# A change to a kernel

A Trainium2 kernel in Tile. Each change is traced through the code before it is run; then its result is given, and at the end why.

## The inputs

From the reference program:

~~~python
kernel_name = 'mk_conv_preact_d4_conv_nchw192_60f436'
~~~

The reference program's inputs, by name, type and shape:

~~~text
x: float32 [8, 192, 56, 56]
L0_conv_filt_w: float32 [192, 200]
L1_conv_ln_gamma: float32 [192]
L1_conv_ln_beta: float32 [192]
L1_conv_in_proj_W: float32 [1024, 64]
L1_conv_conv_W: float32 [512, 4]
L1_conv_conv_b: float32 [512]
L1_conv_x_proj_W: float32 [36, 512]
L1_conv_dt_proj_W: float32 [512, 4]
L1_conv_dt_proj_b: float32 [512]
L1_conv_A_log: float32 [512, 16]
L1_conv_D: float32 [512]
L1_conv_out_proj_W: float32 [64, 512]
L1_conv_proj_W: float32 [192, 192]
L1_conv_proj_b: float32 [192]
L1_conv_skip_scale: float32 [1]
L2_conv_proj_w: float32 [192, 192]
L2_conv_proj_b: float32 [192]
L2_conv_in_proj_w: float32 [768, 192]
L2_conv_conv_w: float32 [384, 4]
L2_conv_conv_b: float32 [384]
L2_conv_xproj_w: float32 [44, 384]
L2_conv_dtproj_w: float32 [384, 12]
L2_conv_dtproj_b: float32 [384]
L2_conv_A_log: float32 [384, 16]
L2_conv_Dp: float32 [384]
L2_conv_out_w: float32 [192, 384]
L3_conv_W_in: float32 [192, 768]
L3_conv_conv_w: float32 [384, 4]
L3_conv_conv_b: float32 [384]
L3_conv_W_x: float32 [44, 384]
L3_conv_W_dt: float32 [384, 12]
L3_conv_b_dt: float32 [384]
L3_conv_A_log: float32 [384, 16]
L3_conv_D: float32 [384]
L3_conv_W_out: float32 [192, 384]
~~~

## The kernel

This version passes the check below. Parts that the changes do not touch are left out, as marked.

~~~python
import math
from contextlib import ExitStack
import numpy as np
import concourse.bass as bass
import concourse.tile as tile
from concourse import mybir
from concourse._compat import with_exitstack
F32 = mybir.dt.float32
BF16 = mybir.dt.bfloat16
AF = mybir.ActivationFunctionType
ALU = mybir.AluOpType
NB, CH, HH, WW = 8, 192, 56, 56
L = HH * WW
NS = 16
CP = 96
NCT = 2
RC = 8
T = RC * WW
NCH = L // T
KK = 5
PADW = WW + KK - 1
EXP_SET = "natural_log_exp_and_others"
IMAGES = range(NB)
NR = NQ = 4
PSUM = bass.MemoryType.PSUM
DRAM = bass.MemoryType.DRAM
class Layer:
    pass
class Step:
    def __init__(self, matmuls, rest, left, cost=None, block=False):
        self.matmuls, self.rest, self.left, self.block = matmuls, rest, left, block
        self.cost = cost if cost is not None else 1.0 if matmuls else 0.3
        self.closes = block
        self.settles = False
def pause(cost=1.0):
    return Step(None, lambda: None, 9, cost)
def settle(cost=2.0):
    step = Step(None, lambda: None, 0, cost)
    step.settles = True
    return step
def flushed(cost=1.0):
    return Step(None, lambda: None, 0, cost)
class Steps:
    def __init__(self):
        self.pending = []
    def flush(self, left=0):
        while len(self.pending) > left:
            self.pending.pop(0)()
    def run(self, steps):
        for step in steps:
            self.flush(step.left)
            if step.matmuls is None:
                step.rest()
            else:
                step.matmuls()
                self.pending.append(step.rest)
@with_exitstack
def conv_mamba_stack(ctx: ExitStack, tc: tile.TileContext, a, out):
    nc = tc.nc
    cst = ctx.enter_context(tc.tile_pool(name="cst", bufs=1))
    xpool = ctx.enter_context(tc.tile_pool(name="xpool", bufs=1))
    dram = ctx.enter_context(tc.tile_pool(name="dram", bufs=1, space=DRAM))
    banks = Layer()
    n_const = [0]
    def const(shape, src=None, eng=None, dt=F32):
        n_const[0] += 1
        t = cst.tile(shape, dt, tag=f"k{n_const[0]}", name=f"k{n_const[0]}")
        if src is not None:
            (eng or nc.sync).dma_start(out=t, in_=src)
        return t
    def mm_tile():
        return banks.mm.tile([128, 512], F32, tag="mm", name="mm")
    def scan_banks(stack):
        banks.mm = stack.enter_context(tc.tile_pool(name="ps_m", bufs=2, space=PSUM))
        banks.y = stack.enter_context(tc.tile_pool(name="ps_y", bufs=1, space=PSUM))
        banks.b = stack.enter_context(tc.tile_pool(name="ps_b", bufs=1, space=PSUM))
        da = stack.enter_context(tc.tile_pool(name="ps_da", bufs=1, space=PSUM))
        banks.da = []
        for i in range(2):
            t = da.tile([128, 1024], F32, tag=f"da{i}", name=f"da{i}")
            nc.vector.memset(t[:, 63:64], 0.0)
            nc.vector.memset(t[:, 512:513], 0.0)
            banks.da.append(t)
    ident = const([128, 128], a["ident"])
    gavg = const([CP, CP], a["gavg"])
    lavg = const([CP, CP], a["lavg"])
    filt = const([CP, NCT, 2, 128])
    nc.vector.memset(filt, 0.0)
    by_tap = a["L0_filt"].rearrange("(t p) f -> p t f", p=CP)
    for k in range(KK):
        nc.sync.dma_start(out=filt[:, :, k // 4, 32 * (k % 4) : 32 * (k % 4) + 32], in_=by_tap[:, :, 40 * k : 40 * k + 32])
        for c0 in (32, 64) if k == 4 else (32 + 32 * (k // 2),):
            c1 = c0 + 16 if k == 4 else c0 + 8 * (k % 2)
            nc.sync.dma_start(out=filt[:, :, 1, c1 : c1 + 8], in_=by_tap[:, :, 40 * k + 32 : 40 * k + 40])
    eps = const([128, 1])
    nc.vector.memset(eps, 1e-5)
    zeros = const([128, 128])
    nc.vector.memset(zeros, 0.0)
    fold = const([128, 32])
    nc.vector.tensor_reduce(fold, ident.rearrange("p (e n) -> p e n", n=4), mybir.AxisListType.X, ALU.add)
    def per_channel(name, p):
        return a[name].rearrange("(t p) -> p t", p=p)
    pick_b = const([96, NQ, 128], dt=BF16)
    nc.vector.memset(pick_b, 0.0)
    for i in range(3):
        nc.vector.tensor_copy(
            pick_b[32 * i : 32 * i + NS].rearrange("k q (e n) -> k q e n", n=4),
            ident[:NS, :NS].rearrange("k (n q) -> k q n", q=NQ).unsqueeze(2).to_broadcast([NS, NQ, 32, 4]),
        )
    minus = const([96, 2, NS], dt=BF16)
    nc.vector.memset(minus, 0.0)
    for m in range(2):
        for i in range(m + 1):
            nc.vector.tensor_scalar_mul(minus[32 * i : 32 * i + NS, m, :], ident[:NS, :NS], -1.0)
    parts = [const([96, T], dt=BF16) for _ in range(2)]
    for t in parts:
        nc.vector.memset(t, 0.0)
    def ssm_weights(pre, nd, rank, twice):
        w = Layer()
        w.pre, w.nd, w.rank = pre, nd, rank
        w.convb = const([128, nd], per_channel(pre + "conv_b", 128), nc.scalar)
        w.dtb = const([128, nd], per_channel(pre + "dt_b", 128), nc.scalar)
        if twice:
            nc.vector.tensor_add(w.dtb, w.dtb, w.dtb)
        w.convw = const([128, nd, 4], a[pre + "conv_w"].rearrange("(j p) k -> p j k", p=128))
        w.dvec = const([128, nd], per_channel(pre + "D", 128))
        w.neg_a = const([128, nd * NR, NQ])
        nc.sync.dma_start(out=w.neg_a, in_=a[pre + "A_log"].rearrange("(g e) (n q) -> (e n) g q", e=32, q=NQ))
        nc.scalar.activation(w.neg_a, w.neg_a, AF.Exp)
        nc.vector.tensor_scalar_mul(w.neg_a, w.neg_a, -1.0)
        return w
    nc.scalar.preload_act_table_set(EXP_SET)
    w1 = ssm_weights("L1_", 4, 4, False)
    w2 = ssm_weights("L2_", 3, 12, False)
    w3 = ssm_weights("L3_", 3, 12, True)
    w1.projb = const([CP, NCT], per_channel("L1_proj_b", CP))
    w2.projb = const([CP, NCT], per_channel("L2_proj_b", CP))
    g96 = const([CP, NCT], per_channel("L1_gamma", CP))
    b96 = const([CP, NCT], per_channel("L1_beta", CP))
    g64 = const([64, 3], per_channel("L1_gamma", 64))
    b64 = const([64, 3], per_channel("L1_beta", 64))
    skip = const([64, 1], a["L1_skip"].partition_broadcast(64))
    skip_d = const([64, 64])
    nc.vector.tensor_scalar_mul(skip_d, ident[:64, :64], skip[:, 0:1])
    w1.inconv = const([128, 2, 512])
    with tc.tile_pool(name="setup", bufs=1) as pool:
        inw = pool.tile([128, 512], F32, tag="inw", name="inw")
        taps = pool.tile([128, 512, 4], F32, tag="taps", name="taps")
        for h in range(2):
            nc.sync.dma_start(out=inw[64 * h : 64 * h + 64], in_=a["L1_in_proj"][:, :512])
        nc.scalar.dma_start(out=taps, in_=a["L1_conv_w"].partition_broadcast(128))
        for h in range(2):
            s = slice(64 * h, 64 * h + 64)
            for k in range(2):
                nc.vector.tensor_mul(w1.inconv[s, k, :], inw[s, :], taps[s, :, 3 - 2 * k - h])
    w1.inz = const([64, 512], a["L1_in_proj"][:, 512:])
    def merge_embedding(pool, w):
        w.inb = pool.tile([128, 2 * w.nd], F32, tag="w_inb", name="w_inb")
        with ExitStack() as stack:
            tmp = stack.enter_context(tc.tile_pool(name="merge", bufs=1))
            proj = tmp.tile([CP, NCT, CH], F32, tag="proj", name="proj")
            nc.sync.dma_start(out=proj, in_=a["L2_proj"].rearrange("(t p) o -> p t o", p=CP))
            turned = tmp.tile([CP, NCT, CH], F32, tag="turned", name="turned")
            for t in range(NCT):
                pm = mm_tile()
                for k in range(NCT):
                    nc.tensor.matmul(
                        pm[:CP, k * CP : (k + 1) * CP], lhsT=proj[:, k, t * CP : (t + 1) * CP], rhs=ident[:CP, :CP],
                        start=True, stop=True,
                    )
                nc.vector.tensor_copy(turned[:, t, :], pm[:CP, :CH])
            for m in range(2 * w.nd):
                pm = mm_tile()
                for t in range(NCT):
                    nc.tensor.matmul(
                        pm[:, :1], lhsT=w.inw[:, t, m * 128 : (m + 1) * 128], rhs=w.projb[:, t : t + 1],
                        start=(t == 0), stop=(t == NCT - 1),
                    )
                nc.vector.tensor_copy(w.inb[:, m : m + 1], pm[:, :1])
            for h in range(2):
                s = slice(h * 384, (h + 1) * 384)
                pms = [mm_tile() for k in range(NCT)]
                for k in range(NCT):
                    for t in range(NCT):
                        nc.tensor.matmul(
                            pms[k][:CP, :384], lhsT=turned[:, t, k * CP : (k + 1) * CP], rhs=w.inw[:, t, s],
                            start=(t == 0), stop=(t == NCT - 1),
                        )
                for k in range(NCT):
                    nc.vector.tensor_copy(w.inw[:, k, s], pms[k][:CP, :384])
    def load_weights(pool, w):
        pre, nd = w.pre, w.nd
        def load(tag, shape, src, eng=nc.sync):
            t = pool.tile(shape, F32, tag=tag, name=tag)
            eng.dma_start(out=t, in_=src)
            return t
        w.xproj = pool.tile([128, nd, w.rank + 2 * NS], F32, tag="w_x", name="w_x")
        xproj = a[pre + "x_proj"].rearrange("(j p) m -> p j m", p=128)
        nc.sync.dma_start(out=w.xproj[:, :, : 2 * NS], in_=xproj[:, :, w.rank :])
        nc.sync.dma_start(out=w.xproj[:, :, 2 * NS :], in_=xproj[:, :, : w.rank])
        w.dtw = pool.tile([2 * NS + w.rank, nd * 128], F32, tag="w_dt", name="w_dt")
        nc.vector.memset(w.dtw[: 2 * NS], 0.0)
        nc.sync.dma_start(out=w.dtw[2 * NS :], in_=a[pre + "dt_proj"])
        if nd == 4:
            w.inb = None
            w.outw = load("w_out", [128, 4, 64], a[pre + "out_proj"].rearrange("(j p) m -> p j m", p=128))
            w.projw = load("w_proj", [64, 3, CH], a[pre + "proj"].rearrange("(i p) o -> p i o", p=64))
        else:
            w.inw = load("w_in", [CP, NCT, 768], a[pre + "in_proj"].rearrange("(t p) m -> p t m", p=CP))
            w.inb = None
            if pre == "L2_":
                merge_embedding(pool, w)
            w.outw = load("w_out", [128, 3, CH], a[pre + "out_proj"].rearrange("(j p) m -> p j m", p=128))
            w.convd = pool.tile([128, nd, 4, 128], F32, tag="w_conv", name="w_conv")
            for j in range(nd):
                for k in range(4):
                    nc.vector.tensor_scalar_mul(w.convd[:, j, k, :], ident, w.convw[:, j, k : k + 1])
        w.dd = pool.tile([128, nd, 128], F32, tag="w_d", name="w_d")
        for j in range(nd):
            nc.vector.tensor_scalar_mul(w.dd[:, j, :], ident, w.dvec[:, j : j + 1])
    norms = [[const([CP, 2, NCT]) for _ in IMAGES] for _ in range(4)]
    stream = [
        [[dram.tile([CP, NCT, T], F32, tag=f"x{layer}_{b}_{c}", name="stream") for c in range(NCH)] for b in IMAGES]
        for layer in range(3)
    ]
    def image(dram_ap, b, c):
        return dram_ap[b, :, c * T : (c + 1) * T].rearrange("(t p) s -> p t s", p=CP)
    def new_stats():
        return xpool.tile([CP, NCT, NCH, 6], F32, tag="stats", name="stats", bufs=3)
    def add_stats(stats, c, xc):
        for t in range(NCT):
            nc.vector.bn_stats(stats[:, t, c, :], xc[:, t, :])
    def group_norm_steps(stats, res):
        st = {}
        def mean():
            st["mv"] = mv = xpool.tile([CP, NCT, 2], F32, tag="gn_mv", name="gn_mv", bufs=2)
            for t in range(NCT):
                nc.vector.bn_aggr(mv[:, t, :], stats[:, t, :, :].rearrange("p c s -> p (c s)"))
            st["ps"] = mm_tile()
            nc.tensor.matmul(st["ps"][:CP, :NCT], lhsT=gavg, rhs=mv[:, :, 0], start=True, stop=True)
        def spread_of_means():
            mv = st["mv"]
            nc.vector.tensor_copy(res[:, 0, :], st["ps"][:CP, :NCT])
            st["d"] = d = xpool.tile([CP, NCT], F32, tag="gn_d", name="gn_d", bufs=2)
            nc.vector.tensor_sub(d, mv[:, :, 0], res[:, 0, :])
            nc.vector.tensor_mul(d, d, d)
            nc.vector.tensor_add(d, d, mv[:, :, 1])
        def var():
            st["ps"] = mm_tile()
            nc.tensor.matmul(st["ps"][:CP, :NCT], lhsT=gavg, rhs=st["d"], start=True, stop=True)
        def rstd():
            nc.scalar.activation(st["d"], st["ps"][:CP, :NCT], AF.Ln, bias=eps[:CP, :])
            nc.scalar.activation(res[:, 1, :], st["d"], AF.Exp, scale=-0.5)
            nc.vector.scalar_tensor_tensor(res[:, 0, :], res[:, 0, :], -1.0, res[:, 1, :], ALU.mult, ALU.mult)
        return [Step(mean, spread_of_means, 0), Step(var, rstd, 0)]
    def normalize(dst, src, gn, t):
        nc.scalar.activation(dst, src, AF.Identity, bias=gn[:, 0, t : t + 1], scale=gn[:, 1, t : t + 1])
    def involution(pool):
        heads = pool.tile([128, 32, 24], BF16, tag="heads", name="heads")
        four = pool.tile([128, 6, 4, 32], BF16, tag="four", name="four")
        for g in range(4):
            s = slice(32 * g, 32 * g + 32)
            nc.vector.tensor_copy(heads[s], ident[s, s].unsqueeze(2).to_broadcast([32, 32, 24]))
        for l in range(4):
            nc.vector.tensor_copy(
                four[:, :, l, :], heads[:, 8 * l : 8 * l + 8, :].rearrange("k h g -> k (h g)").rearrange("k (j e) -> k j e", e=32)
            )
        add_taps = pool.tile([128, 32], F32, tag="add_taps", name="add_taps")
        nc.vector.tensor_reduce(add_taps, ident.rearrange("p (l e) -> p e l", e=32), mybir.AxisListType.X, ALU.add)
        xpads = [pool.tile([CP, NCT, PADW, PADW], F32, tag=f"xpad{i}", name="xpad") for i in range(2)]
        for xpad in xpads:
# ... lines 272 to 286 left out
        def load(b, c):
            xt[b, c] = pool.tile([CP, NCT, T], F32, tag=f"x{c}", name=f"x{c}", bufs=1 if c < 2 else 2)
            nc.sync.dma_start(out=xt[b, c], in_=image(a["x"], b, c))
        def pad(b, c):
            for t in range(NCT):
                normalize(
                    xpads[b % 2][:, t, 2 + c * RC : 2 + (c + 1) * RC, 2 : WW + 2],
                    xt[b, c][:, t, :].rearrange("p (h w) -> p h w", w=WW), norms[0][b], t,
                )
        def shift(b, c):
            n = (RC + KK - 2) * PADW + WW
            shifted[b, c] = x4 = pool.tile([128, 6, (RC + KK - 1) * PADW], F32, tag="shifted", name="shifted", bufs=2)
            flat = xpads[b % 2].rearrange("p t h w -> p t (h w)")
            for l in range(4):
                for jj in range(3):
                    i0 = c * RC * PADW + l
                    nc.sync.dma_start(
                        out=x4[32 * l : 32 * l + 32, jj : jj + 4 : 3, :n], in_=flat[32 * jj : 32 * jj + 32, :, i0 : i0 + n]
                    )
        def filter_rows(b, c, m):
            r0 = c * RC
            if m == 0:
                filters[b, c] = pool.tile([128, 2, 3, T], BF16, tag="parts", name="parts", bufs=2)
            pf = mm_tile()
            for t in range(NCT):
                nc.tensor.matmul(
                    pf[:, :T], lhsT=filt[:, t, m, :], rhs=xpads[b % 2][:, t, r0 + 2 : r0 + 2 + RC, 2 : WW + 2],
                    start=(t == 0), stop=(t == NCT - 1),
                )
            left[m] = pool.tile([128, T], F32, tag="fsb", name="fsb", bufs=2)
            nc.scalar.copy(filters[b, c][:, m, 0, :], pf[:, :T])
            nc.scalar.copy(left[m], pf[:, :T])
        def split_filters(b, c, m):
            parts = filters[b, c]
            nc.gpsimd.tensor_sub(left[m], left[m], parts[:, m, 0, :])
            nc.scalar.copy(parts[:, m, 1, :], left[m])
            nc.gpsimd.tensor_sub(parts[:, m, 2, :], left[m], parts[:, m, 1, :])
        left = {}
        def spread_filters(b, c, items):
            rows = []
            for item in items:
                kind, k, i = item
                fb = fbs[item] = mm_tile()
                if kind == "four":
                    m, g, p, sel = k // 4, k % 4, 128, lambda s, i=i: four[s, i].rearrange("k l e -> k (l e)")
                else:
                    m, g, p = 1, 2 - (i if k == 4 else k < 2), CP
                    h = 16 + 4 * i if k == 4 else 8 * (k % 2) + 4 * i
                    sel = lambda s, h=h: heads[s, h : h + 4, :].rearrange("k h g -> k (h g)")
                rows.append((fb[:p, :T], sel(slice(32 * g, 32 * g + 32)), filters[b, c][32 * g : 32 * g + 32, m]))
            for p in range(3):
                for fb, sel, parts in rows:
                    nc.tensor.matmul(fb, lhsT=sel, rhs=parts[:, p, :], start=(p == 0), stop=(p == 2))
        def multiply(b, c, items):
            r0 = c * RC
            for item in items:
                kind, k, i = item
                if kind == "four":
                    prod = pool.tile([128, T], F32, tag="prod4" if k == 4 else "prod", name="prod", bufs=6 if k == 4 else 7)
                    x = shifted[b, c][:, i, :].rearrange("p (h w) -> p h w", w=PADW)[:, k : k + RC, :WW]
                else:
                    prod = pool.tile([CP, T], F32, tag="one", name="one", bufs=4)
# ... lines 349 to 359 left out
        def add_up():
# ... lines 361 to 366 left out
            if (b, c) not in sums:
                sums[b, c] = [banks.y.tile([128, 512], F32, tag=f"y{t}", name="y_inv") for t in range(NCT)], {}
            ys, count = sums[b, c]
            for e in group:
                j = e[2][2]
                count[j] = count.get(j, 0) + 1
                nc.tensor.matmul(
                    ys[j // 3][32 * (j % 3) : 32 * (j % 3) + 32, :T], lhsT=add_taps, rhs=e[3],
                    start=(count[j] == 1), stop=(count[j] == KK),
                )
                todo.remove(e)
        def finish(b, c):
            assert all(n == KK for n in sums[b, c][1].values())
            for t in range(NCT):
                y = pool.tile([CP, T], F32, tag="one", name="one", bufs=4)
                nc.scalar.copy(y, sums[b, c][0][t][:CP, :T])
                nc.gpsimd.tensor_add(xt[b, c][:, t, :], xt[b, c][:, t, :], y)
        def leave(b, c):
            if c == 0:
                stats_out[b] = new_stats()
            add_stats(stats_out[b], c, xt[b, c])
            nc.sync.dma_start(out=stream[0][b][c], in_=xt[b, c])
        def entry_stats(b, c):
            if c == 0:
                stats_in[b] = new_stats()
            add_stats(stats_in[b], c, xt[b, c])
# ... lines 393 to 448 left out
    def layer_norm_steps(pool, t, p, nk, gam, bet):
        st = {}
        def average(src):
            st["ps"] = mm_tile()
            for i in range(nk):
                nc.tensor.matmul(
                    st["ps"][:p, :T], lhsT=lavg[:p, :p], rhs=src()[:, i, :], start=(i == 0), stop=(i == nk - 1)
                )
        def center():
            v, pm = t(), st["ps"]
            nc.vector.tensor_sub(v, v, pm[:p, :T].unsqueeze(1).to_broadcast([p, nk, T]))
            st["sq"] = pool.tile([CP, 3, T], F32, tag="sq", name="sq")[:p, :nk, :]
            nc.scalar.activation(st["sq"], v, AF.Square)
        def rstd():
            pv = st["ps"]
            nc.scalar.activation(pv[:p, :T], pv[:p, :T], AF.Ln, bias=eps[:p, :])
            nc.scalar.activation(pv[:p, :T], pv[:p, :T], AF.Exp, scale=-0.5)
        def scale():
            v, pv = t(), st["ps"]
            nc.vector.tensor_mul(v, v, pv[:p, :T].unsqueeze(1).to_broadcast([p, nk, T]))
        def affine():
            v = t()
            for i in range(nk):
                nc.scalar.activation(v[:, i, :], v[:, i, :], AF.Identity, bias=bet[:, i : i + 1], scale=gam[:, i : i + 1])
        return [
            Step(lambda: average(t), center, 0, nk), flushed(), pause(1.5),
            Step(lambda: average(lambda: st["sq"]), rstd, 0, nk), flushed(), pause(),
            Step(None, scale, 0), pause(1.5), Step(None, affine, 0), pause(),
        ]
    def table_block(ops):
        ops()
        nc.scalar.preload_act_table_set(EXP_SET)
    def with_gates(ops, u):
        def all_ops():
            ops()
            if u is not None:
                nc.scalar.activation(u.zs, u.zs, AF.Silu)
        table_block(all_ops)
    def project_steps(pool, w, u, conv_mm, conv_cost, running=None, meanwhile=()):
        nd, rank = w.nd, w.rank
        nk = rank + 2 * NS
        def conv(j):
            if j == 0:
                u.xc = pool.tile([128, nd, T], F32, tag="xc", name="xc", bufs=2)
            u.cps[j] = conv_mm(j)
        def conv_out(j):
            nc.scalar.activation(u.xc[:, j, :], u.cps[j][:, :T], AF.Identity, bias=w.convb[:, j : j + 1])
        def silu():
            with_gates(lambda: nc.scalar.activation(u.xc, u.xc, AF.Silu), running)
        def xproj():
            u.ps = mm_tile()
            for j in range(nd):
                nc.tensor.matmul(u.ps[:nk, :T], lhsT=w.xproj[:, j, :], rhs=u.xc[:, j, :], start=(j == 0), stop=(j == nd - 1))
        def xproj_out():
            u.dbl = pool.tile([44, T], F32, tag="dbl", name="dbl", bufs=2)
            nc.scalar.copy(u.dbl[:nk, :], u.ps[:nk, :T])
            nc.scalar.copy(u.parts[:NS, :], u.ps[:NS, :T])
        def left_of_b(m):
            u.left[m] = mm_tile()
            rows = NS if m == 0 else 96
            nc.tensor.matmul(u.left[m][:NS, :T], lhsT=ident[:NS, :NS], rhs=u.dbl[:NS, :], start=True, stop=False)
            nc.tensor.matmul(u.left[m][:NS, :T], lhsT=minus[:rows, m, :], rhs=u.parts[:rows, :], start=False, stop=True)
        def part_of_b(m):
            p0 = 32 * m + 32
            nc.scalar.copy(u.parts[p0 : p0 + NS, :], u.left[m][:NS, :T])
        def rows_out():
            u.bc = dram.tile([NS, 2, T], F32, tag="bc", name="bc", bufs=3)
            for c in range(2):
                nc.sync.dma_start(out=u.bc[:, c, :], in_=u.dbl[c * NS : c * NS + NS, :])
        def row_in(c, q):
            u.rows[c, q] = pool.tile([128, T], F32, tag=f"rows{c}", name="rows", bufs=4)
            by_n = u.bc.rearrange("(n q) c t -> n q c t", q=NQ)[:, q, c]
            nc.sync.dma_start(out=u.rows[c, q], in_=by_n.unsqueeze(0).to_broadcast([32, 4, T]))
        u.rows, u.row_in = {}, row_in
        def delta(j):
            u.dps[j] = mm_tile()
            nc.tensor.matmul(u.dps[j][:, :T], lhsT=w.dtw[:, j * 128 : (j + 1) * 128], rhs=u.dbl[:nk, :], start=True, stop=True)
        def delta_out(j):
            if j == 0:
                u.dt = pool.tile([128, nd, 2, T], F32, tag="dt", name="dt")
            nc.scalar.activation(u.dt[:, j, 0, :], u.dps[j][:, :T], AF.Identity, bias=w.dtb[:, j : j + 1])
        def softplus():
            table_block(lambda: nc.scalar.activation(u.dt[:, :, 0, :], u.dt[:, :, 0, :], AF.Softplus))
        def x_again(j):
            u.xps[j] = mm_tile()
            nc.tensor.matmul(u.xps[j][:, :T], lhsT=ident, rhs=u.xc[:, j, :], start=True, stop=True)
        def dtx(j):
            nc.vector.tensor_mul(u.dt[:, j, 1, :], u.dt[:, j, 0, :], u.xps[j][:, :T])
        def store(j):
            u.ops[j] = dram.tile([128, 2, T], F32, tag="ops", name="ops", bufs=8)
            nc.sync.dma_start(out=u.ops[j], in_=u.dt[:, j])
        u.ops, u.cps, u.dps, u.xps, u.left = {}, {}, {}, {}, {}
        deltas = [Step(lambda j=j: delta(j), lambda j=j: delta_out(j), 1) for j in range(nd)]
        stores = [Step(lambda j=j: x_again(j), lambda j=j: dtx(j), 1 if j > 1 else 9) for j in range(nd)]
        return (
            [Step(lambda j=j: conv(j), lambda j=j: conv_out(j), 1, conv_cost) for j in range(nd)]
            + [settle()], [Step(None, silu, 0, 0.3, block=True), *meanwhile] + [Step(xproj, xproj_out, 9, nd)] * (nd == 3),
            [Step(xproj, xproj_out, 0, nd)] * (nd == 4),
            [Step(None, lambda: None, 2, 3.5)] * (nd == 3) + [Step(lambda: left_of_b(0), lambda: part_of_b(0), 0, 1.3)] + deltas[:1] + [Step(None, rows_out, 2)] + deltas[1:2]
            + [Step(lambda: left_of_b(1), lambda: part_of_b(1), 1, 1.3)] + deltas[2:]
            + [settle()], [Step(None, softplus, 0, 0.3, block=True)] + stores[:2],
            [Step(None, lambda: store(0), 0)] + stores[2:3] + [Step(None, lambda: store(1), 1)]
            + stores[3:] + [Step(None, lambda j=j: store(j), nd - 1 - j) for j in range(2, nd)]
        )
    def evict(w, dst, src, m):
        if w.inb is None:
            nc.scalar.copy(dst, src)
        else:
            nc.scalar.activation(dst, src, AF.Identity, bias=w.inb[:, m : m + 1])
    def gate_steps(pool, w, u, z_mm, z_cost):
        zps = {}
        def gate(j):
            zps[j] = z_mm(j)
        def gate_out(j):
            if j == 0:
                u.zs = pool.tile([128, w.nd, T], F32, tag="zs", name="zs", bufs=2)
            evict(w, u.zs[:, j, :], zps[j][:, :T], w.nd + j)
        return [Step(lambda j=j: gate(j), lambda j=j: gate_out(j), 1, z_cost) for j in range(w.nd)] + [pause(0.5)]
    def ssm_layer(pool, w, jobs, n_slots):
        nd = w.nd
# ... lines 569 to 571 left out
        def pool_units(i):
            if nd == 4:
                last = i + 1 == len(jobs)
                if jobs[i][0] == 0:
                    return {1, 3, 5, 7, 9, 11, 13, 15} if last else {1, 3, 6, 7, 10, 11, 13, 15}
                return {1, 3, 7, 9, 11, 13, 15} | ({5} if last else set())
            return {1, 3, 7, 9, 11} | ({6} if i + 1 == len(jobs) else set())
# ... lines 579 to 581 left out
        for s in range(n_slots):
            carry.append(pool.tile([128, nd, NQ, NR], F32, tag=f"carry{s}", name="carry"))
        reps, brow, uhg, ys = {}, {}, {}, {}
        def load_ops(g):
            i, j = groups[g]
            reps[g] = t = pool.tile([128, NR, 2, T], F32, tag="rep", name="rep", bufs=2)
            for r in range(NR):
                src = us[i].ops[j][32 * r : 32 * r + 32].rearrange("e c t -> e (c t)")
                nc.sync.dma_start(
                    out=t[:, r].rearrange("p c t -> p (c t)"), in_=src.unsqueeze(1).to_broadcast([32, 4, 2 * T])
                )
        def spread_b(k):
            if k in by_pool or k in brow:
                return
            i, j, q = units[k]
            brow[k] = banks.b.tile([128, 512], F32, tag="b", name="b")
            nc.tensor.matmul(brow[k][:, :T], lhsT=pick_b[:, q, :], rhs=us[i].parts, start=True, stop=True)
        def spread_next_b(done):
            n = len(brow)
            if n < len(by_vector) and by_vector[n - 1] <= done:
                spread_b(by_vector[n])
        def decays(k, h):
            i, j, q = units[k]
            t = banks.da[h]
            for r in range(2):
                nc.scalar.activation(
                    t[:, 64 + 449 * r : 512 + 449 * r], reps[k // NQ][:, 2 * h + r, 0, :], AF.Exp, scale=w.neg_a[:, j * NR + 2 * h + r, q : q + 1]
                )
        def inputs_begin(k):
            i, j, q = units[k]
            uhg[k] = pool.tile([128, NR, T + 1], F32, tag="uhg", name="uhg", bufs=9)
            before = zeros[:, :NR] if jobs[i][1] else carry[jobs[i][0]][:, j, q, :]
            nc.scalar.copy(uhg[k][:, :, 0:1], before.unsqueeze(2))
        by_pool = {i * per_job + m for i in range(len(jobs)) for m in pool_units(i)}
        by_vector = [k for k in range(len(units)) if k not in by_pool]
        multiplied = set()
        def inputs_by_pool(k):
            if k not in by_pool:
                return
            i, j, q = units[k]
            b = us[i].rows[0, q].unsqueeze(1).to_broadcast([128, NR, T])
            nc.gpsimd.tensor_mul(uhg[k][:, :, 1:], reps[k // NQ][:, :, 1, :], b)
        def inputs_by_vector(k):
            if k in by_pool or k in multiplied:
                return
            multiplied.add(k)
            b = brow[k][:, :T].unsqueeze(1).to_broadcast([128, NR, T])
            nc.vector.tensor_mul(uhg[k][:, :, 1:], reps[k // NQ][:, :, 1, :], b)
        def scan(k, h):
            v = uhg[k][:, 2 * h : 2 * h + 2, :].rearrange("p r t -> p (r t)")
            nc.vector.tensor_tensor_scan(v, banks.da[h][:, 63:961], v, 0.0, ALU.mult, ALU.add)
        def keep(k):
            i, j, q = units[k]
            nc.scalar.copy(carry[jobs[i][0]][:, j, q, :].unsqueeze(2), uhg[k][:, :, T:])
        def readout(k):
            i, j, q = units[k]
            v = uhg[k][:, :, 1:]
            nc.gpsimd.tensor_mul(v, v, us[i].rows[1, q].unsqueeze(1).to_broadcast([128, NR, T]))
        def reduce(k):
            i, j, q = units[k]
            if q == 0:
                ys[k // NQ] = banks.y.tile([128, 512], F32, tag="y", name="y")
                nc.tensor.matmul(ys[k // NQ][:, :T], lhsT=w.dd[:, j, :], rhs=us[i].xc[:, j, :], start=True, stop=False)
            y = ys[k // NQ]
            for r in range(NR):
                nc.tensor.matmul(y[32 * r : 32 * r + 32, :T], lhsT=fold, rhs=uhg[k][:, r, 1:], start=False, stop=(q == NQ - 1))
        def nothing(k, n):
            if k >= 0 and units[k][2] < NQ - 1:
                for _ in range(n):
                    nc.tensor.matmul(
                        ys[k // NQ][:, : nd * 112], lhsT=zeros, rhs=w.dd.rearrange("p j e -> p (j e)")[:, : nd * 112],
                        start=False, stop=False,
                    )
        def load_of(steps):
            return sum(st.cost for st in steps if st.matmuls)
        def gated(g):
            i, j = groups[g]
            nc.vector.tensor_mul(us[i].zs[:, j, :], us[i].zs[:, j, :], ys[g][:, :T])
        n_places = 2 * per_job
        def bounds(job):
            silu = 8 if nd == 3 else 6
            softplus = silu + (6 if nd == 3 else 8 if job[0] == 1 else 12)
            copies = silu + (4 if nd == 4 else 2)
            return (0, silu), (silu, silu + 2), (silu + 2, copies), (copies, softplus), (softplus, softplus + 1), (softplus + 2, softplus + 4), (softplus + 4, n_places)
        def places(*stretches):
            plan = [[] for _ in range(n_places)]
            for steps, first, end in stretches:
                todo, debt = list(steps), 0.0
                for p in range(first, end):
                    room, closed = (sum(st.cost for st in todo) + debt) / (end - p) - debt, False
                    while todo and (room > 1e-6 and not closed or p == end - 1):
                        if (todo[0].block if p % 2 else todo[0].settles) and p < end - 1:
# ... lines 674 to 697 left out
        decays(0, 1)
        tail = (lambda: None), [], []
        n_units = len(units)
        def load_when_free(k):
            g = len(reps)
            if g < len(groups) and k >= NQ * g - NQ - 1 and groups[g][1] in us[groups[g][0]].ops:
                load_ops(g)
        for k, (i, j, q) in enumerate(units):
            m = k % per_job
            if m == 0:
# ... lines 708 to 713 left out
                else:
                    gates = Step(None, lambda: with_gates(lambda: None, us[i]), 0, 0.3, block=True)
                    plan = places(([gates], 4, 6), (outs + rest, 8, n_places))
                plan[3][:0] = [Step(None, fetch, 2, 0.0)]
            if i + 1 < len(jobs) and m - (per_job - NQ) in pool_rows:
                us[i + 1].row_in(0, m - (per_job - NQ))
# ... lines 720 to 776 left out
    class Chunks:
        def __init__(self, pool, layer):
            self.pool, self.layer = pool, layer
            self.all = []
            for b in IMAGES:
                for c in range(NCH):
                    ck = Layer()
                    ck.b, ck.c, ck.place = b, c, len(self.all)
                    self.all.append(ck)
        def fetch(self, ck):
            ck.x = self.pool.tile([CP, NCT, T], F32, tag="xg", name="xg")
            nc.sync.dma_start(out=ck.x, in_=stream[self.layer - 1][ck.b][ck.c])
        def normalized(self, ck, tag, bufs):
            if ck.place == 0:
                self.fetch(ck)
            v = self.pool.tile([CP, NCT, T], F32, tag=tag, name=tag, bufs=bufs) if tag else ck.x
            for t in range(NCT):
                normalize(v[:, t, :], ck.x[:, t, :], norms[self.layer][ck.b], t)
            return v
        def fetch_next(self, ck):
            if ck.place + 1 < len(self.all):
                self.fetch(self.all[ck.place + 1])
        def fetch_again(self, ck):
            ck.x = self.pool.tile([CP, NCT, T], F32, tag="xr", name="xr")
            nc.sync.dma_start(out=ck.x, in_=stream[self.layer - 1][ck.b][ck.c])
        def leave_steps(self, ck):
            def leave():
                if self.layer == 3:
                    nc.sync.dma_start(out=image(out, ck.b, ck.c), in_=ck.x)
                else:
                    nc.sync.dma_start(out=stream[self.layer][ck.b][ck.c], in_=ck.x)
                    if ck.c == 0:
                        ck.stats = new_stats()
                    else:
                        ck.stats = self.all[ck.place - 1].stats
                    add_stats(ck.stats, ck.c, ck.x)
            def late(k):
                if not made:
                    made.extend(group_norm_steps(ck.stats, norms[self.layer + 1][ck.b]))
                return made[k]
            made = []
            steps = [Step(None, leave, 0)]
            if self.layer < 3 and ck.c == NCH - 1:
                for k in range(2):
                    steps += [Step(lambda k=k: late(k).matmuls(), lambda k=k: late(k).rest(), 0), pause(0.5)]
            return steps
    def mamba_jobs(pool, w):
        jobs = []
        chunks = Chunks(pool, 1)
        cks = chunks.all
        for ck in cks:
            c = ck.c
            def norm(c=c, ck=ck):
                def gnorm():
                    ck.xn = chunks.normalized(ck, None, 1)
                def slices():
                    xn = ck.xn
                    xs = pool.tile([128, 3, T + 3], F32, tag="xs", name="xs", bufs=2)
                    ck.xs = xs
                    if c == 0:
                        nc.gpsimd.memset(xs[:64, :, 0:2], 0.0)
                        nc.gpsimd.memset(xs[64:, :, 0:3], 0.0)
                    else:
                        before = cks[ck.place - 1].xs
                        nc.scalar.copy(xs[:64, :, 0:2], before[:64, :, T : T + 2])
                        nc.scalar.copy(xs[64:, :, 0:3], before[64:, :, T : T + 3])
                    for h in range(2):
                        for p0, p1, i, src in ((0, 64, 0, xn[0:64, 0, :]), (0, 32, 1, xn[64:96, 0, :]),
                                               (32, 64, 1, xn[0:32, 1, :]), (0, 64, 2, xn[32:96, 1, :])):
                            nc.sync.dma_start(out=xs[64 * h + p0 : 64 * h + p1, i, 2 + h : T + 2 + h], in_=src)
                return (
                    [Step(None, gnorm, 2)] + layer_norm_steps(pool, lambda: ck.xn, CP, NCT, g96, b96)
                    + [Step(None, slices, 2)]
                )
            ck.norm = norm
            def finish(c=c, ck=ck):
                pps = {}
                def proj(t):
                    pps[t] = mm_tile()
                    for i in range(3):
                        nc.tensor.matmul(
                            pps[t][:CP, :T], lhsT=w.projw[:, i, t * CP : (t + 1) * CP], rhs=ck.y[:, i, :],
                            start=(i == 0), stop=(i == 2),
                        )
                def add(t):
                    nc.vector.scalar_tensor_tensor(
                        ck.x[:, t, :], pps[t][:CP, :T], w.projb[:, t : t + 1], ck.x[:, t, :], ALU.add, ALU.add
                    )
                return layer_norm_steps(pool, lambda: ck.y, 64, 3, g64, b64) + [
                    Step(lambda t=t: proj(t), lambda t=t: add(t), 1, 3) for t in range(NCT)
                ] + [pause()] + chunks.leave_steps(ck)
            for i in range(3):
                def prepare(u, *beside, i=i, ck=ck, norm=norm):
                    def conv_mm(j):
                        pm = mm_tile()
                        for k in range(2):
                            nc.tensor.matmul(
                                pm[:, :T], lhsT=w.inconv[:, k, j * 128 : (j + 1) * 128],
                                rhs=ck.xs[:, i, 2 - 2 * k : 2 - 2 * k + T], start=(k == 0), stop=(k == 1),
                            )
                        return pm
                    convs, *others, stores = project_steps(pool, w, u, conv_mm, 2, *beside)
                    if i == 0:
                        stores = stores + [Step(None, lambda: chunks.fetch_next(ck), 2)]
                        if ck.place == 0:
                            convs = norm() + convs
                    return convs, *others, stores
                def gates(u, i=i, ck=ck):
                    normed = cks[ck.place + 1].norm() if i == 2 and ck.place + 1 < len(cks) else []
                    def z_mm(j):
                        pm = mm_tile()
                        nc.tensor.matmul(
                            pm[:, :T], lhsT=w.inz[:, j * 128 : (j + 1) * 128], rhs=ck.xs[:64, i, 2 : T + 2], start=True, stop=True
                        )
                        return pm
                    return normed + gate_steps(pool, w, u, z_mm, 1)
                def after(u, i=i, ck=ck, finish=finish):
                    def out_proj():
                        u.ps = mm_tile()
                        nc.tensor.matmul(u.ps[:64, :T], lhsT=skip_d, rhs=ck.xs[:64, i, 2 : T + 2], start=True, stop=False)
                        for j in range(4):
                            nc.tensor.matmul(u.ps[:64, :T], lhsT=w.outw[:, j, :], rhs=u.zs[:, j, :], start=False, stop=(j == 3))
                    def leave():
                        if i == 0:
                            ck.y = pool.tile([64, 3, T], F32, tag="y", name="y")
                        nc.scalar.copy(ck.y[:, i, :], u.ps[:64, :T])
                    def fetch():
                        if i == 2:
                            chunks.fetch_again(ck)
                    return fetch, [Step(out_proj, leave, 1, 5)], finish() if i == 2 else []
                jobs.append((i, c == 0, prepare, gates, after))
        return jobs
    def dense_jobs(pool, w, layer):
        jobs = []
        chunks = Chunks(pool, layer)
        cks = chunks.all
        for ck in cks:
            c = ck.c
            def in_mm(m, ck=ck):
                pm = mm_tile()
                for k in range(NCT):
                    nc.tensor.matmul(
                        pm[:, :T], lhsT=w.inw[:, k, m * 128 : (m + 1) * 128], rhs=ck.v[:, k, :],
                        start=(k == 0), stop=(k == NCT - 1),
                    )
                return pm
            def norm(ck=ck):
                def gnorm():
                    ck.v = chunks.normalized(ck, "v", 2)
                return [Step(None, gnorm, 2), Step(None, lambda: chunks.fetch_next(ck), 2)]
            ck.norm = norm
            def prepare(u, *beside, c=c, ck=ck, in_mm=in_mm):
                xps = {}
                def xin(j):
                    xps[j] = in_mm(j)
                def xin_out(j):
                    if j == 0:
                        ck.xin = pool.tile([128, w.nd, T + 3], F32, tag="xin", name="xin", bufs=2)
                        if c == 0:
                            nc.gpsimd.memset(ck.xin[:, :, 0:3], 0.0)
                        else:
                            nc.scalar.copy(ck.xin[:, :, 0:3], cks[ck.place - 1].xin[:, :, T : T + 3])
                    evict(w, ck.xin[:, j, 3:], xps[j][:, :T], j)
                def conv_mm(j):
                    pm = mm_tile()
                    for k in range(4):
                        nc.tensor.matmul(pm[:, :T], lhsT=w.convd[:, j, k, :], rhs=ck.xin[:, j, k : k + T], start=(k == 0), stop=(k == 3))
                    return pm
                convs, *others = project_steps(pool, w, u, conv_mm, 4, *beside)
                return (
                    (ck.norm() + [pause()] if ck.place == 0 else [])
                    + [Step(lambda j=j: xin(j), lambda j=j: xin_out(j), 1 if j else 0, 2) for j in range(w.nd)]
                    + convs, *others,
                )
            def gates(u, ck=ck, in_mm=in_mm):
                normed = cks[ck.place + 1].norm() if ck.place + 1 < len(cks) else []
                return normed + gate_steps(pool, w, u, lambda j: in_mm(w.nd + j), 2)
            def after(u, ck=ck):
                ops = {}
                def out_proj(t):
                    ops[t] = mm_tile()
                    for j in range(3):
                        nc.tensor.matmul(
                            ops[t][:CP, :T], lhsT=w.outw[:, j, t * CP : (t + 1) * CP], rhs=u.zs[:, j, :],
                            start=(j == 0), stop=(j == 2),
                        )
                def add(t):
                    nc.vector.tensor_add(ck.x[:, t, :], ck.x[:, t, :], ops[t][:CP, :T])
                return (
                    lambda: chunks.fetch_again(ck), [Step(lambda t=t: out_proj(t), lambda t=t: add(t), 1, 3) for t in range(NCT)],
                    [pause()] + chunks.leave_steps(ck),
                )
            jobs.append((0, c == 0, prepare, gates, after))
        return jobs
    with ExitStack() as stack:
        banks.y = stack.enter_context(tc.tile_pool(name="ps_iy", bufs=1, space=PSUM))
        banks.mm = stack.enter_context(tc.tile_pool(name="ps_im", bufs=6, space=PSUM))
        pool = stack.enter_context(tc.tile_pool(name="inv", bufs=1))
        with tc.manual_schedule():
            involution(pool)
    for layer, w in enumerate((w1, w2, w3), 1):
        with ExitStack() as stack:
            scan_banks(stack)
            pool = stack.enter_context(tc.tile_pool(name=f"ssm{layer}", bufs=1))
# ... lines 981 to 986 left out
def kernel(**inputs):
    import concourse.bacc as bacc
    from concourse.bass_utils import run_bass_kernel_spmd
    def arr(v):
        return np.ascontiguousarray(np.asarray(v))
    arrays = {"x": arr(inputs["x"]).reshape(NB, CH, L), "L0_filt": arr(inputs["L0_conv_filt_w"])}
    p = "L1_conv_"
    arrays |= {
# ... lines 995 to 1034 left out
    }
    arrays["ident"] = np.eye(128, dtype=np.float32)
    arrays["gavg"] = np.kron(np.eye(16), np.full((6, 6), 1.0 / 6)).astype(np.float32)
    arrays["lavg"] = np.full((CP, CP), 1.0 / CH, np.float32)
    nc = bacc.Bacc("TRN2", target_bir_lowering=False, num_devices=1)
    feed, args = {}, {}
    for name, v in arrays.items():
        feed[f"in_{name}"] = v
        args[name] = nc.dram_tensor(f"in_{name}", v.shape, mybir.dt.from_np(v.dtype), kind="ExternalInput").ap()
    out = nc.dram_tensor("out_0", (NB, CH, L), F32, kind="ExternalOutput").ap()
    with tile.TileContext(nc) as tc:
        conv_mamba_stack(tc, args, out)
    r = run_bass_kernel_spmd(nc, [feed], core_ids=[0])
    return r.results[0]["out_0"].reshape(NB, CH, HH, WW)
~~~

## The check

Each version is built for the chip and then run in the instruction-level simulator with its race detector on. The run must end, and the outputs must be finite and agree with the reference within bounds. A version can fail by a data race, a semaphore race, a deadlock, NaN or inf, wrong values, a read of memory that it has not written, or a refusal by the build. The simulator fills memory that was never written with NaN and refuses most reads of bytes that still belong to an earlier tile. Tile gives a tile its slot at its first write; tiles of one tag take their slots in the order in which the code first writes them, while other ready work may be reordered; a deadlock over slots is found when the kernel is built. The race detector takes semaphore waits and drains, with what follows from them, as order. Queue order serves between TensorE's matmuls and transposes, except in the row-tile case below; on another engine it does not order a compute instruction's write after an earlier compute instruction's read, whatever the distance. It also counts as data races, when nothing orders them, two engines on one PSUM bank and 32-partition quadrant, reads included; two matmuls from different row tiles of one tiling mode into one bank and quadrant; and two Pool instructions in which different Q7 cores both read or both write the same 16 partitions, the cores being counted from each operand's start partition. A wait on an engine's compute instruction covers its earlier compute instructions. Most reads of SBUF or PSUM bytes last written under another tensor's name are refused, padding included.

## Change 1, to the kernel above

~~~diff
--- before.py
+++ after.py
@@ -140,6 +140,9 @@
     g64 = const([64, 3], per_channel("L1_gamma", 64))
     b64 = const([64, 3], per_channel("L1_beta", 64))
     skip = const([64, 1], a["L1_skip"].partition_broadcast(64))
+    centers = const([64, 2, 64])
+    nc.vector.tensor_scalar_mul(centers[:, 1, :], lavg[:64, :64], -1.0)
+    nc.vector.tensor_add(centers[:, 0, :], ident[:64, :64], centers[:, 1, :])
     skip_d = const([64, 64])
     nc.vector.tensor_scalar_mul(skip_d, ident[:64, :64], skip[:, 0:1])
     w1.inconv = const([128, 2, 512])
@@ -205,6 +208,21 @@
             w.inb = None
             w.outw = load("w_out", [128, 4, 64], a[pre + "out_proj"].rearrange("(j p) m -> p j m", p=128))
             w.projw = load("w_proj", [64, 3, CH], a[pre + "proj"].rearrange("(i p) o -> p i o", p=64))
+            for t in range(NCT):
+                pm = mm_tile()
+                for i in range(3):
+                    nc.tensor.matmul(
+                        pm[:CP, :1], lhsT=w.projw[:, i, t * CP : (t + 1) * CP], rhs=b64[:, i : i + 1],
+                        start=(i == 0), stop=(i == 2),
+                    )
+                nc.vector.tensor_add(w.projb[:, t : t + 1], w.projb[:, t : t + 1], pm[:CP, :1])
+            for i in range(3):
+                nc.vector.tensor_scalar_mul(w.projw[:, i, :], w.projw[:, i, :], g64[:, i : i + 1])
+            pm = mm_tile()
+            for i in range(3):
+                nc.tensor.matmul(pm[:64, :CH], lhsT=lavg[:64, :64], rhs=w.projw[:, i, :], start=(i == 0), stop=(i == 2))
+            for i in range(3):
+                nc.vector.tensor_sub(w.projw[:, i, :], w.projw[:, i, :], pm[:64, :CH])
         else:
             w.inw = load("w_in", [CP, NCT, 768], a[pre + "in_proj"].rearrange("(t p) m -> p t m", p=CP))
             w.inb = None
@@ -853,18 +871,40 @@
                 pps = {}
                 def proj(t):
                     pps[t] = mm_tile()
+                    nc.tensor.matmul(pps[t][:CP, :T], lhsT=ident[:CP, :CP], rhs=ck.x[:, t, :], start=True, stop=False)
                     for i in range(3):
                         nc.tensor.matmul(
                             pps[t][:CP, :T], lhsT=w.projw[:, i, t * CP : (t + 1) * CP], rhs=ck.y[:, i, :],
-                            start=(i == 0), stop=(i == 2),
+                            start=False, stop=(i == 2),
                         )
-                def add(t):
-                    nc.vector.scalar_tensor_tensor(
-                        ck.x[:, t, :], pps[t][:CP, :T], w.projb[:, t : t + 1], ck.x[:, t, :], ALU.add, ALU.add
-                    )
-                return layer_norm_steps(pool, lambda: ck.y, 64, 3, g64, b64) + [
-                    Step(lambda t=t: proj(t), lambda t=t: add(t), 1, 3) for t in range(NCT)
-                ] + [pause()] + chunks.leave_steps(ck)
+                def out(t):
+                    nc.scalar.activation(ck.x[:, t, :], pps[t][:CP, :T], AF.Identity, bias=w.projb[:, t : t + 1])
+                st = {}
+                def centered(i):
+                    st[i] = mm_tile()
+                    for k in range(3):
+                        nc.tensor.matmul(
+                            st[i][:64, :T], lhsT=centers[:, int(k != i), :], rhs=ck.y[:, k, :], start=(k == 0), stop=(k == 2)
+                        )
+                def square(i):
+                    if i == 0:
+                        st["sq"] = pool.tile([CP, 3, T], F32, tag="sq", name="sq")
+                    nc.scalar.activation(st["sq"][:64, i, :], st[i][:64, :T], AF.Square)
+                def variance():
+                    st["ps"] = mm_tile()
+                    for i in range(3):
+                        nc.tensor.matmul(
+                            st["ps"][:64, :T], lhsT=lavg[:64, :64], rhs=st["sq"][:64, i, :], start=(i == 0), stop=(i == 2)
+                        )
+                def rstd():
+                    pv = st["ps"]
+                    nc.scalar.activation(pv[:64, :T], pv[:64, :T], AF.Ln, bias=eps[:64, :])
+                    nc.scalar.activation(pv[:64, :T], pv[:64, :T], AF.Exp, scale=-0.5)
+                def scale():
+                    nc.vector.tensor_mul(ck.y, ck.y, st["ps"][:64, :T].unsqueeze(1).to_broadcast([64, 3, T]))
+                return [Step(lambda i=i: centered(i), lambda i=i: square(i), 1, 3) for i in range(3)] + [
+                    pause(1.0), Step(variance, rstd, 0, 3), flushed(), pause(), Step(None, scale, 0), pause(1.5),
+                ] + [Step(lambda t=t: proj(t), lambda t=t: out(t), 1, 4) for t in range(NCT)] + [pause()] + chunks.leave_steps(ck)
             for i in range(3):
                 def prepare(u, *beside, i=i, ck=ck, norm=norm):
                     def conv_mm(j):
~~~

### Trace

1. The diff, hunk by hunk.
   - Hunk 1: a new constant `centers` [64, 2, 64] F32 (512 bytes per partition), written by two VectorE instructions from `lavg` and `ident`.
   - Hunk 2: in `load_weights`, `nd == 4` branch, three `mm_tile()` allocations. `w1.projb` is updated in place, `w.projw` is scaled by `g64`, and a column mean is subtracted.
   - Hunk 3: in `finish`, `proj` gains an identity matmul of `ck.x`. `add` on VectorE becomes `out` on ScalarE. `layer_norm_steps` is replaced by `centered`/`square`/`variance`/`rstd`/`scale` (tags `mm`, `sq`). The affine is gone.

2. `centers` values. `lavg` holds 1/192. `centers[:, 1, :]` = -1/192 everywhere, and `centers[:, 0, :]` = I - 1/192. `lavg` and `ident` are loaded earlier under their own names, and Tile derives the waits. Both inputs of the add start at partition 0, so no quadrant mismatch arises.

3. Algebra of the centred copies. For i = 0 the loop picks `centers[:, int(k != i), :]`: k=0 takes index 0, k=1 and k=2 take index 1. The sum is y0 - (sum of all 192 channels)/192, which is y0 minus the mean. i=1 and i=2 follow the same pattern. Both matrices are symmetric, so `lhsT` needs no transpose. `variance` sums `lavg` times the squares over three slices, the mean square of the centred values, on each of 64 output partitions.

4. Is the missing centring of `ck.y` made up for? `scale` leaves y·r, uncentred. The required result is the sum over p of (y_p - mean)·r·g_p·W_po. That equals r times the sum of y_p·(g_p·W_po - mean over p of g·W). The load code multiplies `projw` by `g64[:, i : i + 1]`. It forms the mean with `lavg[:64, :64]` over i=0..2 into `pm[:64, :192]` and subtracts it from each slice. The three subtractions follow the whole accumulation, so no slice changes before it is averaged. The identity holds.

5. Is beta folded with the right weights? The first added loop reads `w.projw` before the `g64` scaling and adds the sum of W_po·b_p to `w.projb[:, t]`. Beta is not multiplied by gamma or by r, so raw W is correct. Shapes: `lhsT` [64, 96], rhs [64, 1], output `pm[:96, :1]`, matching column t of `projb` [96, 2]. The t-th block of 96 output channels matches `per_channel(..., CP)`. The in-place scaling is a write after a TensorE read of the same tile, which Tile's tracking orders.

6. Do banks exist when `load_weights` calls `mm_tile()`? The layer loop calls `scan_banks(stack)` before it opens the `ssm` pool that `load_weights` receives. The call itself is in left-out lines, but it needs that pool. The added tiles are each consumed by VectorE before a third is needed: t=0, t=1, then the mean tile reuses t=0's slot after its add. The last tile is released after the third subtraction.

7. Residual through PSUM. `proj` starts with `lhsT=ident[:CP, :CP]`, K=96, 448 columns, `start=True`, then three K=64 matmuls with `start=False`. The region is partitions 0-95 and columns 0-447 throughout, so has_written is set on every column that is added to. 448 columns of fp32 are 1792 bytes, within one 2 KiB bank. All operands start at partition 0, so no pair uses distinct row tiles of one mode. `out` computes PSUM + `projb`, giving x + Wᵀn + b, with the new beta term inside `projb`.

8. Which `ck.x` does the identity matmul read? `normalized(ck, None, 1)` normalises the `xg` tile in place, which would be wrong as a residual. `fetch_again` rebinds `ck.x` to the `xr` tile with the raw stream. That `fetch` is placed at `plan[3][:0]`, while `outs + rest` starts at place 8 on the visible plan. The matmul therefore sees `xr`, and the DMA wait is tracked. `out(t)` overwrites slice t after its own matmul group has read it. The `proj(1)` group reads only slice 1, so `out(0)` does not disturb it.

9. Deferred execution, first to last trip.
   - `centered(0)`, left 1: matmuls, pending [sq0].
   - `centered(1)`: flush to 1 leaves sq0, second mm tile, pending [sq0, sq1].
   - `centered(2)`: sq0 runs and creates `st["sq"]`, then the third tile reuses that slot.
   - `pause` flushes nothing.
   - `variance`, left 0: sq1 and sq2 run, so all three slices of `sq` are written before they are read; then its own tile is taken.
   - `flushed()` runs `rstd`.
   - `scale` runs at left 0, reading the finished `st["ps"]`.
   - `proj(0)` then `proj(1)` hold two tiles, and `leave` with left 0 flushes `out(1)` before the store and the stats.

   Only partitions 0-63 of `sq` are touched, on both sides.

10. Could the `mm` tag, bufs=2, deadlock when other stretches interleave? `st["ps"]` is held from `variance` to `scale`, over `flushed(), pause()`. `delta` steps with left 1 can keep two tiles alive, but in their own, earlier stretch. The old chain held its second average tile over exactly `flushed(), pause(), Step(None, scale, 0)`, so the length of the hold has not grown. The placement can shift: the old list's cost was about 20.6 and the new about 25.8, with nine units in `centered` where three and a pause stood. The deciding body of `places` is partly left out, so this remains a residual risk and not a finding. In `centered` itself each tile has a reader queued through the same FIFO `pending`, like the other left-1 steps.

11. Does `sq`, one slot, collide with the next chunk's norm? `norm()` of the next chunk rides in `gates` of job i=2, and `finish` of this chunk is `rest` after that job's out projection. The following norm comes with the next i=2. Each use ends at its variance matmul, and the lives do not interleave on the printed structure. `ck.y`, one slot, is next created by `leave` of the following chunk's i=0 job, later than this `rest`.

12. Engine legality. `scale` has one PSUM input and one SBUF input. `projb` add and `projw` subtract likewise. ScalarE reads PSUM and writes fp32 SBUF. `rstd` writes fp32 back to PSUM in place. Ln, Exp, Square and Identity are the functions the removed code used, so no new function enters the table set. The Trainium skill's PSUM page requires engines to be kept apart per bank and quadrant; each tile here is one bank, with reader after writer through a tracked dependency.

13. Names and numerics. The local `out(t)` lives inside `finish`; `leave` in `Chunks` uses the outer `out`, unaffected. The uncentred scaling relies on cancellation in fp32 with weights whose column mean is about zero, a rounding effect only. `centers` adds 512 bytes and `sq` keeps its shape, so the space change is small.

14. Weighing. No wrong index, operand or ordering emerged. The riskiest new access is the identity matmul's read of `ck.x`, closed by `ck.x = self.pool.tile([CP, NCT, T], F32, tag="xr", name="xr")` ahead of `rest`. The remaining doubt is `mm` slot pressure under shifted placement, which would show as a deadlock at build. The forecast is a pass.

Verdict before the run: it passes the check (chance of passing: 83 in 100).

### Result

The version read memory that it had not written, or went out of bounds.

~~~text
RuntimeError: Attempt to read data for sbuf tensor y_90817 (id: 8293) accessed memory that's potentially conflicting with
  - y_89530 (line 941, id: 8195)
~~~

## Trying a fix

The message says that a read of SBUF tensor `y_90817` touched bytes that still belong to `y_89530`, an earlier tile of the one-slot tag "y" (`ck.y`). Job i=2 queues `Step(out_proj, leave, 1, 5)`, whose `leave` writes `ck.y[:, 2, :]`. The removed list began with an average step of left 0, which ran that `leave` before reading. The new list begins with `centered(0)` at left 1. `flush(1)` lets a lone pending `leave` stay, and the matmuls read all three slices, the last unwritten. The line `Step(lambda i=i: centered(i), lambda i=i: square(i), 1, 3)` set this off. A repair must empty `pending` before the first `centered`. Left 0 there suffices; `centered(1)` and `centered(2)` only follow their own squares. `variance` and the leaving store already use left 0.

~~~diff
--- before.py
+++ after.py
@@ -903,5 +903,5 @@
                 def scale():
                     nc.vector.tensor_mul(ck.y, ck.y, st["ps"][:64, :T].unsqueeze(1).to_broadcast([64, 3, T]))
-                return [Step(lambda i=i: centered(i), lambda i=i: square(i), 1, 3) for i in range(3)] + [
+                return [Step(lambda i=i: centered(i), lambda i=i: square(i), 1 if i else 0, 3) for i in range(3)] + [
                     pause(1.0), Step(variance, rstd, 0, 3), flushed(), pause(), Step(None, scale, 0), pause(1.5),
                 ] + [Step(lambda t=t: proj(t), lambda t=t: out(t), 1, 4) for t in range(NCT)] + [pause()] + chunks.leave_steps(ck)
~~~

With left 0, the pending `leave` of job i=2 is issued before `centered(0)`, so slice 2 is written under the new tile's name and the matmul waits for it. Costs and places stay the same, no tile is added, and flushing earlier only shortens the lives of `mm` tiles, so a slot deadlock is unlikely. What remains is a fault hidden behind this one, such as an error in the folded weights or a pending order set in left-out lines. A pass is likely. Chance of passing: 90 in 100.

The patched version passed the check.

The run confirms that emptying `pending` before the first `centered` cures the fault. The patched version was not run on a chip. The whole change is kept. The only flushing added is at `centered(0)`, where the removed list also had left 0, so `out_proj`'s `leave` can no longer stay deferred past those matmuls. The try took `centered(0)` to follow `out_proj` with no flush between, which rests partly on left-out lines; the runs fit it. The folding of `g64` and `b64` was not tested alone.

## Why change 1 failed

`Steps.run` issues a step's matmuls at once and defers its `rest`, and `flush(left)` leaves `left` entries pending. A step whose matmuls read what a pending `rest` writes therefore needs a left small enough to flush it. This rule comes from the code. Before the change, `Step(lambda: average(t), center, 0, nk)` met it.

A chip would be harmed: by the code, the read precedes its write in program order, so no wait can supply the new values, and stale ones enter the variance (not run).

The trace in hindsight. Step 9 went wrong. It wrote "`centered(0)`, left 1: matmuls, pending [sq0]", assuming an empty list on entry. In the failing chunk the true states, once `flush(1)` has run, are [leave], then [leave, sq0]. Comparing the left of the removed first step with that of the new one, with the step ahead in `outs + rest` in view, would have shown it.

Step 11 named `leave` as the maker of `ck.y` but looked only at the next chunk, not at when slice 2 of this one is written. Step 8 checked the same handover for `ck.x` only. Step 14 therefore ranked the wrong access as riskiest, and its statement that no wrong ordering emerged is false.

The costs in step 10 recount correctly (20.6 and 25.8), and the algebra of steps 3 to 5 holds. The slot deadlock it left open did not occur in the patched version.

To carry over. When a chain of deferred steps gets a new first step, start the hand run with what the preceding step leaves pending, and check that the new step's `left` flushes every pending write its matmuls read.
